# A change to a kernel

A Trainium2 kernel in raw Bass. Each change is traced through the code before it is run; then its result is given, and at the end why.

## The inputs

From the reference program:

~~~python
kernel_name = 'mk_macaron_d1_jaxref_r8_874586'
_drawn_inputs = setup_inputs
def setup_inputs(seed: int=0):
    np.random.seed(seed)
    _w = jnp.asarray
    def _L0_attn_setup():
        import jax, jax.numpy as jnp
        import numpy as np
        B, T, C = (64, 32, 128)
        N_HEAD, HEAD_SIZE, KV_RANK = (16, 64, 128)
        BLOCK_SIZE = 32
        key = jax.random.key(seed)
        ks = jax.random.split(key, 5)
        HD = N_HEAD * HEAD_SIZE
        def init(k, shape):
            fan_in = shape[0]
            bound = 1.0 / np.sqrt(fan_in)
            return jax.random.uniform(k, shape, jnp.float32, -bound, bound)
        return {'x': jax.random.normal(ks[0], (B, T, C), jnp.float32), 'w_kv_down': init(ks[1], (C, KV_RANK)), 'w_kv_up': init(ks[2], (KV_RANK, 2 * HD)), 'w_q': init(ks[3], (C, HD)), 'w_out': init(ks[4], (HD, C))}
    _L0_attn_in = _L0_attn_setup()
    def _L0_ffn_setup():
        import jax, jax.numpy as jnp
        import numpy as np
        D_MODEL = 128
        HIDDEN = 512
        NUM_EXPERTS = 8
        TOP_K = 2
        NUM_SHARED = 2
        def _gelu(x):
            return jax.nn.gelu(x, approximate=False)
        key = jax.random.key(seed)
        ks = jax.random.split(key, 12)
        s = 0.02
        return {'x': jax.random.normal(ks[0], (2, 256, D_MODEL), dtype=jnp.float32), 'rW': jax.random.normal(ks[1], (D_MODEL, NUM_EXPERTS), dtype=jnp.float32) * s, 'rb': jnp.zeros((NUM_EXPERTS,), dtype=jnp.float32), 'W1': jax.random.normal(ks[2], (NUM_EXPERTS, D_MODEL, HIDDEN), dtype=jnp.float32) * s, 'b1': jnp.zeros((NUM_EXPERTS, HIDDEN), dtype=jnp.float32), 'W2': jax.random.normal(ks[3], (NUM_EXPERTS, HIDDEN, D_MODEL), dtype=jnp.float32) * s, 'b2': jnp.zeros((NUM_EXPERTS, D_MODEL), dtype=jnp.float32), 'sW1': jax.random.normal(ks[4], (NUM_SHARED, D_MODEL, HIDDEN), dtype=jnp.float32) * s, 'sb1': jnp.zeros((NUM_SHARED, HIDDEN), dtype=jnp.float32), 'sW2': jax.random.normal(ks[5], (NUM_SHARED, HIDDEN, D_MODEL), dtype=jnp.float32) * s, 'sb2': jnp.zeros((NUM_SHARED, D_MODEL), dtype=jnp.float32)}
    _L0_ffn_in = _L0_ffn_setup()
    _d = {'L0_attn_x': _L0_attn_in['x'], 'L0_attn_w_kv_down': _L0_attn_in['w_kv_down'], 'L0_attn_w_kv_up': _L0_attn_in['w_kv_up'], 'L0_attn_w_q': _L0_attn_in['w_q'], 'L0_attn_w_out': _L0_attn_in['w_out'], 'L0_ffn_rW': _L0_ffn_in['rW'], 'L0_ffn_rb': _L0_ffn_in['rb'], 'L0_ffn_W1': _L0_ffn_in['W1'], 'L0_ffn_b1': _L0_ffn_in['b1'], 'L0_ffn_W2': _L0_ffn_in['W2'], 'L0_ffn_b2': _L0_ffn_in['b2'], 'L0_ffn_sW1': _L0_ffn_in['sW1'], 'L0_ffn_sb1': _L0_ffn_in['sb1'], 'L0_ffn_sW2': _L0_ffn_in['sW2'], 'L0_ffn_sb2': _L0_ffn_in['sb2']}
    _x0 = _d['L0_attn_x']
    _d['L0_attn_x'] = jax.random.normal(jax.random.fold_in(jax.random.key(seed), 1), (1, 2048, 128), dtype=_x0.dtype)
    del _x0
    return _d
def setup_inputs(seed=0):
    import zlib
    import numpy as np
    out = dict(_drawn_inputs(seed))
    spreads = {'L0_ffn_rb': (0.0, 0.1),
     'L0_ffn_b1': (0.0, 0.465),
     'L0_ffn_b2': (0.0, 0.1),
     'L0_ffn_sb1': (0.0, 0.472),
     'L0_ffn_sb2': (0.0, 0.1)}
    factors = {'L0_attn_w_kv_down': 3.661,
     'L0_attn_w_kv_up': 3.688,
     'L0_attn_w_q': 8.0,
     'L0_attn_w_out': 3.715}
    for name, (base, spread) in spreads.items():
        noise = np.random.default_rng([zlib.crc32(name.encode()), seed]).standard_normal(out[name].shape)
        drawn = base * np.exp(spread * noise) if base else spread * noise
        out[name] = jnp.asarray(drawn.astype(out[name].dtype))
    for name, factor in factors.items():
        out[name] = (out[name] * factor).astype(out[name].dtype)
    return out
~~~

## The kernel

This version passes the check below. Parts that the changes do not touch are left out, as marked.

~~~python
from contextlib import ExitStack
import numpy as np
import concourse.bass as bass
from concourse import mybir
F32 = mybir.dt.float32
F32R = mybir.dt.float32r
BF16 = mybir.dt.bfloat16
ALU = mybir.AluOpType
ACT = mybir.ActivationFunctionType
AX = mybir.AxisListType
P = 128
BANK = 512
# ... lines 13 to 15 left out
GQ = BANK // P
# ... lines 17 to 20 left out
def macaron_kernel(nc, x, w_kv_down, w_kv_up, w_q, w_out, rW, rb, W1, b1, W2, b2, sW1, sb1, sW2, sb2, out):
    T, C = x.shape[1], x.shape[2]
    TILES = T // P
    GROUPS = T // BANK
    HD = w_q.shape[1]
    DH = 64
    PAIRS = HD // (2 * DH)
    E, _, HID = W1.shape
    S = sW1.shape[0]
    ALL = E + S
    HT = HID // P
    SCALE = float(DH) ** -0.5
    STEPS = head_steps(TILES)
    NS = len(STEPS)
    CHUNKS = max_chunks(TILES)
# ... lines 36 to 39 left out
    assert C == P and TILES % GQ == 0 and NS % 4 == 0 and TILES * E == P
    UNIT_LAST = [STEPS.index((g, GQ * g + GQ - 1)) for g in range(GROUPS)]
    def unit_ended(n):
        head, s = n // NS, n % NS
        return GROUPS * head + UNIT_LAST.index(s) if s in UNIT_LAST else None
    PIECES = 2 * (T // BANK)
    PROJ = PIECES + T // BANK
# ... lines 47 to 50 left out
    V_STEPS = T // BANK + len(V_SLOTS)
    CHUNK_FROM = {"A": 3, "B": 3}
# ... lines 53 to 56 left out
    with ExitStack() as ctx:
        def sb(name, shape, dt=F32):
            return ctx.enter_context(nc.sbuf_tensor(name, shape, dt))
        def sem(name):
            return ctx.enter_context(nc.semaphore(name))
        bank = [ctx.enter_context(nc.psum_tensor(f"bank{i}", [P, BANK], F32)) for i in range(8)]
# ... lines 63 to 65 left out
        xnT = sb("xnT", [P, T])
        xnT_hi = sb("xnT_hi", [P, T], F32R)
        xnT_lo = sb("xnT_lo", [P, T], F32R)
        qk_stage = sb("qk_stage", [P, 2, T])
# ... lines 70 to 72 left out
        V1 = TILES * (DH + 1)
# ... lines 74 to 80 left out
        hbuf = sb("hbuf", [P, 2 * HT, BANK])
        b1_rows = hbuf[0:ALL * HT, 2 * HT - 1, 0:P]
        b2_rows = hbuf[0:ALL, 2 * HT - 2, 0:P]
        w_all = qk_stage[:].rearrange("p a (b c) -> p (a b) c", c=BANK)
        stat = sb("stat", [P, 6, TILES])
        bn = sb("bn", [P, TILES, 6])
        mean_var = sb("mean_var", [P, TILES, 2])
        gate = sb("gate", [P, 7, TILES, E])
        rev = sb("rev", [P, E])
        wT = latT[0:E, :]
        minus_half = sb("minus_half", [P, TILES])
        euler = sb("euler", [P, TILES])
        ident = sb("ident", [P, P])
        ident_b = sb("ident_b", [P, P], BF16)
        mask_qk = sb("mask_qk", [P, P], BF16)
        mask_kq = sb("mask_kq", [P, P], BF16)
# ... lines 97 to 112 stand in the diff
                  "B": v_B[:, V1:2 * V1].rearrange("p (a d) -> p a d", d=DH + 1)}
        v_stage = hbuf[:, 2:4, :].rearrange("p a (b d) -> p (a b) d", d=DH)
        prob = hbuf[:, 0:2, :]
        oT = hbuf[:, 4:4 + GROUPS, :]
        max_part = sb("max_part", [P, TILES, GROUPS])
        max_q = sb("max_q", [P, TILES])
        max_hi = sb("max_hi", [TILES, P], F32R)
        max_lo = sb("max_lo", [TILES, P], F32R)
        raw = sb("raw", [P, 2, BANK])
        sums = sb("sums", [DH, 2, BANK // DH])
        inv_sums = sb("inv_sums", [DH, 2, BANK // DH])
        inv_row = raw[96:97, :, :]
        inv_all = [w1_lo_flat[0:DH, ALL * HID - BANK:ALL * HID].bitcast(F32),
                   gate[:].rearrange("p a b c -> p (a b c)")[0:DH, 0:BANK]]
        product = raw
        yT = sb("yT", [P, T])
        HALF = {"A": (0, DH), "B": (DH, P)}
        OTHER = {"A": (DH, P), "B": (0, DH)}
        def w2_lo(e):
            if e < W2_KEPT:
                return w2_lo_kept[:, e, :, :]
            at = (e - W2_KEPT) * HID
            return v_B[:, at:at + HID].rearrange("p (h d) -> p h d", d=P)
        RING = 4
        def w1_raw(e):
            return w_all[:, RING + e % 2, :]
        def w2_raw(e):
            return w_all[:, RING + 2 + e % 2, :].rearrange("p (h d) -> p h d", d=P)
        def proj_bank(k):
            return bank[6 + k % 2]
        def max_ring(h, n):
# ... lines 144 to 151 stand in the diff
        w2_loaded = [sem(f"w2_loaded_{e}") for e in range(ALL)]
        pool_step, consts_ready = sem("pool_step"), sem("consts_ready")
        dve_step = sem("dve_step")
        var_ready, rstd_ready, xn_ready = sem("var_ready"), sem("rstd_ready"), sem("xn_ready")
        xnT_mm, xnT_copied, xnT_split = sem("xnT_mm"), sem("xnT_copied"), sem("xnT_split")
        xnT_rounded, prob_split, v_lo_ready = sem("xnT_rounded"), sem("prob_split"), sem("v_lo_ready")
        v_hi_ready, constant_parts = sem("v_hi_ready"), sem("constant_parts")
        w1_hi_ready, w1_lo_ready = sem("w1_hi_ready"), sem("w1_lo_ready")
        w2_hi_ready, w2_lo_ready = sem("w2_hi_ready"), sem("w2_lo_ready")
        w_spread = [sem(f"w_spread_{i}") for i in range(RING)]
        h_split, weighted, ffn_mm, ffn_added = sem("h_split"), sem("weighted"), sem("ffn_mm"), sem("ffn_added")
        gate_mm, gap_ready, gap_exp = sem("gate_mm"), sem("gap_ready"), sem("gap_exp")
        gate_ready, wT_mm, wT_copied = sem("gate_ready"), sem("wT_mm"), sem("wT_copied")
        b1_mm, b1T_ready = sem("b1_mm"), sem("b1T_ready")
        bn_done = sem("bn_done")
        rows_split = sem("rows_split")
        o_copied, sums_spread, inverted = sem("o_copied"), sem("sums_spread"), sem("inverted")
        inv_gathered, inv_spread = sem("inv_gathered"), sem("inv_spread")
        h_mm, gelu_done, y_mm, y_added = sem("h_mm"), sem("gelu_done"), sem("y_mm"), sem("y_added")
        lat_mm, lat_copied = sem("lat_mm"), sem("lat_copied")
        wpair_loaded = sem("wpair_loaded")
        wo_loaded, yT_cleared = sem("wo_loaded"), sem("yT_cleared")
# ... lines 174 to 180 stand in the diff
        CR_GELU, CR_Y, CR_YA, CR_HS = HT, 2, 8, 2 * HT
        CR_ST, CR_PV, CR_O, CR_MX, CR_OP, CR_PS = 2, 4, 2, 2, 1, 2
        UNITS = 2 * GROUPS
        resid_flat = resid[:].rearrange("p a c -> p (a c)")
        x_tok = x.rearrange("o (a p) c -> p (o a) c", p=P)
        out_tok = out.rearrange("o (a p) c -> p (o a) c", p=P)
        block = ctx.enter_context(nc.Block())
        @block.sync
        def _(sp):
            for g in range(GROUPS):
                tiles = slice(g * GQ, g * GQ + GQ)
                sp.dma_start(resid[:, tiles, :], x_tok[:, tiles, :]).then_inc(x_loaded[g], 16)
            sp.dma_start(rw_sb[:], rW).then_inc(small_loaded, 16)
            sp.dma_start(rb_all[:], rb.rearrange("(a e) -> a e", a=1).broadcast_to([P, E])).then_inc(small_loaded, 16)
            sp.dma_start(b1_rows[0:S * HT, :], sb1.rearrange("e (h p) -> (e h) p", p=P)).then_inc(small_loaded, 16)
            sp.dma_start(b1_rows[S * HT:ALL * HT, :], b1.rearrange("e (h p) -> (e h) p", p=P)).then_inc(small_loaded, 16)
# ... lines 197 to 220 left out
            for e in range(ALL):
                load_w1(0, e)
                load_w2(0, e)
                if e == 5:
                    sp.wait_ge(wT_copied, GROUPS)
                if e >= 5:
                    spread_weight(0, 0, e - 3)
            for e in range(ALL - 3, ALL):
                spread_weight(0, 0, e)
            spread_weights(0)
            def load_wpair(pair):
                at = pair * P
                sp.dma_start(wpair[:, 1, :], w_q[:, bass.ds(at, P)]).then_inc(wpair_loaded, 16)
                sp.dma_start(wpair[:, 0, :], w_kv_up[:, bass.ds(at, P)]).then_inc(wpair_loaded, 16)
                sp.dma_start(wpair[:, 2, :], w_kv_up[:, bass.ds(at + HD, P)]).then_inc(wpair_loaded, 16)
            def duplicate(h, n):
# ... lines 237 to 248 stand in the diff
            def spread_inverse(p, u):
                unit = UNITS * p + u
                sp.wait_ge(o_copied, unit + 1 + CR_O)
                sp.dma_start(sums[:, u % 2, :], raw[DH:DH + 1, u % 2, :]).then_inc(sums_spread, 16)
                sp.wait_ge(inverted, unit + 1)
                sp.dma_start(inv_row[:, u % 2, :], inv_sums[:, u % 2, :]).then_inc(inv_gathered, 16)
                sp.wait_ge(inv_gathered, 16 * unit + 16)
# ... lines 256 to 261 stand in the diff
                if not first:
                    spread_inverse(p, -1)
                spread_inverse(p, 0)
                if not first:
                    sp.wait_ge(op_mm, GROUPS * p)
                sp.dma_start(wo_pair[:], w_out[bass.ds(p * P, P), :]).then_inc(wo_loaded, 16)
                duplicate("B", 2 * p + 1)
                spread_inverse(p, 1)
                spread_inverse(p, 2)
                max_rows("B", 2 * p + 1)
                spread_inverse(p, 3)
                spread_inverse(p, 4)
                if not last:
                    duplicate("A", 2 * p + 2)
                spread_inverse(p, 5)
                if last:
                    sp.wait_ge(lo_ready, PIECES * 2 * PAIRS)
                    sp.wait_ge(hi_ready, PIECES * 2 * PAIRS)
                    for e in range(T // HID):
                        load_w1(1, e)
                spread_inverse(p, 6)
                if not last:
                    max_rows("A", 2 * p + 2)
            pair_body(0, first=True)
# ... lines 286 to 289 left out
            for e in range(T // HID, ALL):
# ... lines 291 to 299 left out
            for g in range(GROUPS):
                sp.wait_ge(ffn_added, GROUPS + g + 1)
                tiles = slice(g * GQ, g * GQ + GQ)
                sp.dma_start(out_tok[:, tiles, :], resid[:, tiles, :]).then_inc(out_stored, 16)
            sp.wait_ge(out_stored, 16 * GROUPS)
        @block.gpsimd
        def _(pool):
            pool.memset(ident[:], 0.0).then_inc(pool_step, 1)
            pool.memset(mask_qk[:], 0.0).then_inc(pool_step, 1)
            pool.memset(mask_kq[:], 0.0).then_inc(pool_step, 1)
            pool.memset(minus_half[:], -0.5).then_inc(pool_step, 1)
            pool.wait_ge(pool_step, 4)
            pool.affine_select(out=ident[:], in_=ident[:], compare_op=ALU.not_equal, fill=1.0, base=0,
                               pattern=[[-1, P]], channel_multiplier=1).then_inc(pool_step, 1)
            pool.affine_select(out=mask_qk[:], in_=mask_qk[:], compare_op=ALU.is_ge, fill=NEG, base=0,
                               pattern=[[-1, P]], channel_multiplier=1).then_inc(pool_step, 1)
            pool.affine_select(out=mask_kq[:], in_=mask_kq[:], compare_op=ALU.is_ge, fill=NEG, base=0,
# ... lines 317 to 328 stand in the diff
            pool.tensor_copy(ident_b[:], ident[:]).then_inc(consts_ready, 1)
            def rstd(norm):
                for g in range(GROUPS):
                    tiles = slice(g * GQ, g * GQ + GQ)
                    pool.wait_ge(var_ready, GROUPS * norm + g + 1)
                    pool.tensor_tensor(stat[:, 4, tiles], stat[:, 3, tiles], minus_half[:, tiles], ALU.pow)\
                        .then_inc(rstd_ready, 1)
            def second_choice(f):
                pool.wait_ge(gap_ready, f + 1)
                pool.tensor_tensor(stat[:, 4, :], euler[:], stat[:, 0, :], ALU.pow).then_inc(gap_exp, 1)
            def lo_w1(f, e):
                pool.wait_ge(w1_hi_ready, f * ALL + e + 1)
                pool.tensor_tensor(w1_lo[:, e, :], w1_raw(e), w1_hi[:, e, :].bitcast(F32),
                                   ALU.subtract).then_inc(w1_lo_ready, 1)
            def lo_w2(f, e):
                pool.wait_ge(w2_loaded[e], 16 * f + 16)
                pool.wait_ge(w2_hi_ready, e + 1)
                pool.tensor_tensor(w2_lo(e), w2_raw(e), w2_hi[:, e, :, :].bitcast(F32),
                                   ALU.subtract).then_inc(w2_lo_ready, 1)
            def split_w1(e):
                pool.wait_ge(w1_loaded[e], 32)
                pool.tensor_copy(w1_hi[:, e, :], w1_raw(e)).then_inc(w1_hi_ready, 1)
                lo_w1(1, e)
            rstd(0)
            lo_w1(0, 0)
            lo_w1(0, 1)
            for e in range(ALL):
                lo_w2(0, e)
                if e == 0:
                    second_choice(0)
                if e + 2 < ALL:
# ... lines 360 to 374 stand in the diff
                pool.tensor_tensor(dst[h][o_lo:o_hi, cols], qk_stage[lo:hi, m % 2, cols],
                                   rounded[h][lo:hi, cols].bitcast(F32), ALU.subtract).then_inc(lo_ready, 1)
                pool.wait_ge(lo_ready, PIECES * n + m + 1)
            def split_v_B(p, half):
                tiles = slice(half * TILES // 2, (half + 1) * TILES // 2)
                pool.wait_ge(v_hi_ready, V_STEPS * p + GROUPS + half + 1)
                pool.tensor_tensor(v_lo_0["B"][:, tiles, 0:DH], v_stage[:, tiles, :],
                                   v_hi_one["B"][:, tiles, 0:DH].bitcast(F32), ALU.subtract).then_inc(v_lo_ready, 1)
                pool.wait_ge(v_lo_ready, V_STEPS * p + GROUPS + half + 1)
            def pair_body(p, last=False):
                for m in range(PIECES):
                    split_lo("B", 2 * p + 1, m, p)
                for half in range(len(V_SLOTS)):
                    split_v_B(p, half)
                if not last:
                    for m in range(PIECES):
                        split_lo("A", 2 * p + 2, m, p + 1)
            for m in range(PIECES):
                split_lo("A", 0, m, 0)
# ... lines 394 to 396 left out
            pool.wait_ge(pv_mm, 2 * NS * (PAIRS - 1) + NS + CR_PV)
            for e in range(T // HID):
                split_w1(e)
            rstd(2)
            pool.wait_ge(pv_mm, 2 * NS * PAIRS + CR_PV)
            for e in range(T // HID, ALL):
                split_w1(e)
                if e == T // HID:
# ... lines 405 to 408 left out
        def _(act):
# ... lines 410 to 412 left out
            def copy_xnT(norm, rounded=False, groups=range(GROUPS)):
                for g in groups:
                    cols = slice(g * BANK, (g + 1) * BANK)
                    act.wait_ge(xnT_mm, GROUPS * norm + g + 1)
                    act.activation(xnT[:, cols], bank[g][:], ACT.Copy).then_inc(xnT_copied, 1)
                    if rounded:
                        act.activation(xnT_hi[:, cols], bank[g][:], ACT.Copy).then_inc(xnT_rounded, 1)
            def ffn(f):
                copy_xnT(2 * f, rounded=True)
                act.wait_ge(b1T_ready, 1)
                def group(g, first=False):
                    for e in range(ALL):
                        y_at = (f * GROUPS + g) * ALL + e
                        act.wait_ge(y_mm, y_at - 2 + 1 + CR_Y)
                        for ht in range(HT):
                            at = y_at * HT + ht
                            act.wait_ge(h_mm, at + 1)
                            act.wait_ge(h_split, at - 2 * HT + 1 + CR_HS)
                            act.activation(hbuf[:, e % 2 * HT + ht, :], bank[ht][:], ACT.Gelu,
                                           bias=b1T[:, e, ht:ht + 1])
                            act.activation(h_hi[e % 2][:, ht, :], bank[ht][:], ACT.Gelu,
                                           bias=b1T[:, e, ht:ht + 1]).then_inc(gelu_done, 1)
                        if first and f == 0 and e + W1_AHEAD < ALL:
                            round_w1(e + W1_AHEAD)
                        if first and e in WT_AT:
                            for i in range(2):
                                n = 2 * WT_AT.index(e) + i
                                act.wait_ge(wT_mm, GROUPS * f + n + 1)
                                act.activation(wT[:, n * BANK:(n + 1) * BANK], bank[4 + i][0:E, :], ACT.Copy)\
                                   .then_inc(wT_copied, 1)
                group(0, first=True)
                with act.Fori(1, GROUPS) as g:
                    group(g)
            def round_w1(e):
                act.wait_ge(w1_loaded[e], 16)
                act.activation(w1_hi[:, e, :], w1_raw(e), ACT.Copy).then_inc(w1_hi_ready, 1)
            for e in range(W1_AHEAD):
                round_w1(e)
# ... lines 451 to 457 stand in the diff
                if k < PIECES:
                    lo, hi = HALF["A"]
                    round_piece("A", k, proj_bank(k)[lo:hi, :])
                    act.activation(qk_stage[:, k % 2, k // 2 * BANK:(k // 2 + 1) * BANK], proj_bank(k)[:], ACT.Copy)\
                       .then_inc(staged, 1)
                else:
                    tiles = slice(GQ * (k - PIECES), GQ * (k - PIECES) + GQ)
                    v = proj_bank(k)[:].rearrange("p (a d) -> p a d", a=GQ)
                    act.activation(v_hi_one["A"][:, tiles, 0:DH], v[:, :, 0:DH], ACT.Copy).then_inc(v_hi_ready, 1)
                    act.activation(v_stage[:, tiles, :], v[:, :, DH:P], ACT.Copy).then_inc(staged, 1)
            act.wait_ge(y_added, GROUPS * ALL + CR_YA)
            copy_xnT(1, groups=[0])
            for g in range(GROUPS):
                if g + 1 < GROUPS:
                    copy_xnT(1, groups=[g + 1])
                act.wait_ge(lat_mm, g + 1)
# ... lines 474 to 478 left out
            def round_v(p, half):
                tiles = slice(half * TILES // 2, (half + 1) * TILES // 2)
                act.activation(v_hi_one["B"][:, tiles, 0:DH], v_stage[:, tiles, :], ACT.Copy).then_inc(v_hi_ready, 1)
            def copy_output(p, u):
                unit = UNITS * p + u
                last_step = NS * (u // GROUPS) + UNIT_LAST[u % GROUPS]
                act.wait_ge(pv_mm, 2 * NS * p + last_step + 1 + CR_PV)
                act.wait_ge(normalised, unit - 1 + CR_O)
                act.activation(raw[0:DH + 1, u % 2, :], bank[2 + u % 2][0:DH + 1, :], ACT.Copy).then_inc(o_copied, 1)
            def pair_body(p, first=False, last=False):
                for n in range(2 * NS):
                    s, head = n % NS, n // NS
                    g, j = STEPS[s]
                    at = max(GQ * g, j)
                    width = (GQ * g + GQ - at) * P
                    act.wait_ge(st_mm, 2 * NS * p + n + 1)
                    act.wait_ge(prob_split, 2 * NS * p + n - 2 + 1 + CR_PS)
                    act.activation(prob[:, n % 2, 0:width], bank[n % 2][:, 0:width], ACT.Exp, scale=SCALE)
                    act.wait_ge(pv_mm, 2 * NS * p + n - 4 + 1 + CR_PV)
                    act.activation(prob_hi[:, n % 4, 0:width], bank[n % 2][:, 0:width], ACT.Exp, scale=SCALE)\
                       .then_inc(exp_done, 1)
                    u = unit_ended(n - COPY_LAG)
                    if u is not None and not (first and u < 0):
                        copy_output(p, u)
                    if head == 0 and s < PIECES:
                        lo, hi = HALF["B"]
                        round_piece("B", s, qk_stage[lo:hi, s % 2, s // 2 * BANK:(s // 2 + 1) * BANK])
                    if head == 0 and s in V_SLOTS:
                        if s == V_SLOTS[0]:
                            act.wait_ge(pv_mm, 2 * NS * p + CR_PV)
# ... lines 509 to 515 left out
            pair_body(0, first=True)
# ... lines 517 to 522 left out
        def _(dve):
            step = [0]
            def link(ins):
                step[0] += 1
                ins.then_inc(dve_step, 1)
# ... lines 528 to 530 left out
            def stats(n, g):
                tiles = slice(g * GQ, g * GQ + GQ)
                for t in range(g * GQ, g * GQ + GQ):
                    dve.bn_stats(bn[:, t, :], resid[:, t, :]).then_inc(bn_done, 1)
                for t in range(g * GQ, g * GQ + GQ):
                    dve.wait_ge(bn_done, TILES * n + t + 1)
                    ins = dve.bn_aggr(mean_var[:, t, :], bn[:, t, :])
                link(ins)
                dve.tensor_scalar(stat[:, 3, tiles], mean_var[:, tiles, 1], EPS, None, ALU.add).then_inc(var_ready, 1)
            def apply(n, g):
                dve.wait_ge(rstd_ready, GROUPS * n + g + 1)
                for t in range(g * GQ, g * GQ + GQ):
                    ins = dve.tensor_scalar(xn[:, t, :], resid[:, t, :], mean_var[:, t, 0:1], stat[:, 4, t:t + 1],
                                            ALU.subtract, ALU.mult)
                ins.then_inc(xn_ready, 1)
            def add_back(f, g):
                dve.wait_ge(ffn_mm, GROUPS * f + g + 1)
                part = resid_flat[:, g * BANK:(g + 1) * BANK]
                dve.tensor_tensor(part, bank[g][:], part, ALU.add).then_inc(ffn_added, 1)
                dve.wait_ge(ffn_added, GROUPS * f + g + 1)
            def ffn(f):
                for g in range(GROUPS):
                    cols = slice(g * BANK, (g + 1) * BANK)
                    dve.wait_ge(xnT_copied, GROUPS * 2 * f + g + 1)
                    dve.wait_ge(xnT_rounded, GROUPS * f + g + 1)
                    ins = dve.tensor_tensor(xnT_lo[:, cols], xnT[:, cols], xnT_hi[:, cols].bitcast(F32), ALU.subtract)
                ins.then_inc(xnT_split, 1)
# ... lines 558 to 563 left out
                group(0, f, first=True)
# ... lines 565 to 594 left out
            def weigh_output(g, e, f):
# ... lines 596 to 602 left out
                if e < S:
                    ins = dve.tensor_scalar(product[:, e % 2, :], y, bias, 0.5 / S, ALU.add, ALU.mult)
                else:
# ... lines 606 to 608 left out
                    ins = dve.scalar_tensor_tensor(out=product[:, e % 2, :], in0=y, scalar=bias,
                                                   in1=w_all[:, slot, :], op0=ALU.add, op1=ALU.mult)
                ins.then_inc(weighted, 1)
# ... lines 612 to 614 left out
            def group(g, f, first=False):
                for e in range(ALL):
                    y_at = (f * GROUPS + g) * ALL + e
                    dve.wait_ge(y_mm, y_at - 2 + 1 + CR_Y)
                    for ht in range(HT):
                        dve.wait_ge(gelu_done, y_at * HT + ht + 1 + CR_GELU)
                        dve.tensor_tensor(h_lo[e % 2][:, ht, :], hbuf[:, e % 2 * HT + ht, :],
                                          h_hi[e % 2][:, ht, :].bitcast(F32), ALU.subtract).then_inc(h_split, 1)
                    if first and f == 0 and e + 1 < ALL:
                        round_w2(e + 1)
                    if first and e == 0:
# ... lines 626 to 628 left out
                    elif not first:
# ... lines 630 to 654 left out
            def reduce_chunk(h, n, c):
                i, part = CHUNKS[c]
                width = min(BANK, (i + 1) * P - part * BANK)
                dve.wait_ge(mx_mm, MU * n + c + 1)
                ring = max_ring(h, n)
                dve.reduce_max(max_part[:, i, part:part + 1], bank[ring[c % len(ring)]][:, 0:width], axis=AX.X)\
# ... lines 661 to 664 left out
            def split_rows(h, n, first=False):
                src = bank[4][0:TILES, 0:P]
                dve.wait_ge(mx_mm, MU * n + NC + 1)
                if not first:
                    dve.wait_ge(rows_loaded, 32 * n)
                dve.tensor_copy(max_hi[:], src).then_inc(rows_split, 1)
                dve.wait_ge(rows_split, n + 1)
                dve.tensor_tensor(max_lo[:], src, max_hi[:].bitcast(F32), ALU.subtract).then_inc(mx_read, 1)
                dve.wait_ge(mx_read, MU * n + MU + CR_MX)
                dve.sem_inc(rows_ready, 1)
            def invert(p, u):
                unit = UNITS * p + u
                dve.wait_ge(sums_spread, 16 * unit + 16)
                if not (isinstance(p, int) and unit < 2):
                    dve.wait_ge(inv_gathered, 16 * (unit - 1))
                dve.reciprocal(inv_sums[:, u % 2, :], sums[:, u % 2, :]).then_inc(inverted, 1)
            def normalise(p, u):
                unit, g = UNITS * p + u, u % GROUPS
                lo, hi = HALF["AB"[u // GROUPS % 2]]
                dve.wait_ge(inv_spread, 16 * unit + 16)
                if not (isinstance(p, int) and p == 0) and 0 <= u < GROUPS:
                    dve.wait_ge(op_mm, GROUPS * (p - 1) + g + 1)
                dve.tensor_tensor(oT[lo:hi, g, :], raw[0:DH, u % 2, :], inv_all[u % 2][:], ALU.mult)\
                   .then_inc(normalised, 1)
            def add_projected(p, g):
                dve.wait_ge(op_mm, GROUPS * p + g + 1)
                dve.wait_ge(op_added, GROUPS * p + g + CR_OP)
                part = yT[:, g * BANK:(g + 1) * BANK]
                dve.tensor_tensor(part, bank[7][:], part, ALU.add).then_inc(op_added, 1)
            def return_group(g):
                dve.wait_ge(returned_mm, g + 1)
                part = resid_flat[:, g * BANK:(g + 1) * BANK]
                dve.tensor_tensor(part, bank[4 + g % 2][:], part, ALU.add).then_inc(returned, 1)
            def split_v_A(pair, i):
                tiles = slice(GQ * i, GQ * i + GQ)
                v = proj_bank(PIECES + i)[:].rearrange("p (a d) -> p a d", a=GQ)[:, :, 0:DH]
                dve.wait_ge(v_hi_ready, V_STEPS * pair + i + 1)
                dve.wait_ge(staged, PROJ * pair + PIECES + i + 1)
                dve.tensor_tensor(v_lo_0["A"][:, tiles, 0:DH], v, v_hi_one["A"][:, tiles, 0:DH].bitcast(F32),
                                  ALU.subtract).then_inc(v_lo_ready, 1)
            def split_prob(p, n):
                g, j = STEPS[n % NS]
                width = (GQ * g + GQ - max(GQ * g, j)) * P
                dve.wait_ge(exp_done, 2 * NS * p + n + 1 + CR_ST)
                dve.wait_ge(pv_mm, 2 * NS * p + n - 2 + 1 + CR_PV)
                dve.tensor_tensor(prob_lo[:, n % 2, 0:width], prob[:, n % 2, 0:width],
                                  prob_hi[:, n % 4, 0:width].bitcast(F32), ALU.subtract).then_inc(prob_split, 1)
            for g in range(GROUPS):
                for c in chunks_of(g):
                    reduce_chunk("A", 0, c)
# ... lines 715 to 718 left out
            split_rows("A", 0, first=True)
            def pair_body(p, first=False, last=False):
                for n in range(2 * NS):
                    s, head = n % NS, n // NS
                    here, nxt = "AB"[head], "BA"[head]
                    number = 2 * p + 1 + head
                    if not (first and n == 0):
# ... lines 726 to 737 left out
                    if u is not None and not (first and u < 0):
                        invert(p, u)
                    u = unit_ended(n - NORM_LAG)
                    if u is not None and not (first and u < 0):
                        normalise(p, u)
                    u = unit_ended(n - PROJECT_LAG - 1)
                    if u is not None and u < 0 and not first:
# ... lines 745 to 750 left out
            pair_body(0, first=True)
# ... lines 752 to 772 left out
        def _(pe):
            pe.sem_inc(y_mm, CR_Y)
            pe.sem_inc(pv_mm, CR_PV)
            def three_pass(dst, l_hi, l_lo, r_hi, r_lo):
                pe.matmul(dst, l_hi, r_hi, start=True, stop=False)
                pe.matmul(dst, l_hi, r_lo, start=False, stop=False)
                return pe.matmul(dst, l_lo, r_hi, start=False, stop=True)
# ... lines 780 to 782 left out
            def gates(f, g):
                pe.wait_ge(xnT_copied, GROUPS * 2 * f + g + 1)
                for t in range(g * GQ, g * GQ + GQ):
                    ins = pe.matmul(bank[4][:, t * E:(t + 1) * E], xnT[:, t * P:(t + 1) * P], rw_sb[:],
                                    start=True, stop=True)
                if g == GROUPS - 1:
                    ins.then_inc(gate_mm, 1)
            def transpose_xn(n, groups=range(GROUPS)):
                for g in groups:
                    pe.wait_ge(xn_ready, GROUPS * n + g + 1)
                    for t in range(GQ):
                        ins = pe.transpose(bank[g][:, t * P:(t + 1) * P], xn[:, g * GQ + t, :], ident[:])
                    ins.then_inc(xnT_mm, 1)
            def ffn(f):
# ... lines 797 to 812 left out
                def second_layer(g, e):
# ... lines 814 to 818 left out
                    dst = bank[6 + e % 2][:]
                    for ht in range(HT):
                        hi, lo = h_hi[e % 2][:, ht, :], h_lo[e % 2][:, ht, :]
                        pe.matmul(dst, w2_hi[:, e, ht, :], hi, start=ht == 0, stop=False)
                        pe.matmul(dst, w2_hi[:, e, ht, :], lo, start=False, stop=False)
                        ins = pe.matmul(dst, w2_lo(e)[:, ht, :], hi, start=False, stop=ht == HT - 1)
                    ins.then_inc(y_mm, 1)
                def group(g, first=False):
                    x_hi = xnT_hi[:, bass.ds(g * BANK, BANK)]
                    x_lo = xnT_lo[:, bass.ds(g * BANK, BANK)]
                    for e in range(ALL):
                        pe.wait_ge(w1_lo_ready, f * ALL + e + 1)
                        for ht in range(HT):
                            at = ((f * GROUPS + g) * ALL + e) * HT + ht
                            pe.wait_ge(gelu_done, at - HT + 1 + CR_GELU)
                            cols = slice(ht * P, (ht + 1) * P)
# ... lines 835 to 838 left out
                        elif not first:
                            second_layer(g - 1, ALL - 1)
                        if first and e in WT_AT:
                            pe.wait_ge(gate_ready, f + 1)
                            for i in range(2):
# ... lines 844 to 846 left out
                                for t in range(GQ):
                                    ins = pe.transpose(bank[4 + i][0:E, t * P:(t + 1) * P],
                                                       gate[:, 6, n * GQ + t, :], ident[:])
                                ins.then_inc(wT_mm, 1)
                group(0, first=True)
# ... lines 852 to 855 left out
                for g in range(GROUPS):
                    pe.wait_ge(y_added, (f * GROUPS + g + 1) * ALL + CR_YA)
                    for t in range(GQ):
                        tile = g * GQ + t
                        ins = pe.transpose(bank[g][:, t * P:(t + 1) * P], yT[:, tile * P:(tile + 1) * P], ident[:])
                    ins.then_inc(ffn_mm, 1)
# ... lines 862 to 864 left out
            def project(pair, k):
                if k == 0:
                    pe.wait_ge(wpair_loaded, 48 * pair + 48)
                if k >= 2:
                    pe.wait_ge(staged, PROJ * pair + k - 1)
                if k >= PIECES + 2:
                    pe.wait_ge(v_lo_ready, V_STEPS * pair + k - PIECES - 1)
                if k == 1 and not (isinstance(pair, int) and pair == 0):
                    pe.wait_ge(op_added, GROUPS * (pair - 1) + CR_OP)
                if k == 0 and not (isinstance(pair, int) and pair == 0):
                    pe.wait_ge(staged, PROJ * pair)
                    pe.wait_ge(mx_read, MU * 2 * pair + CR_MX)
                if k < PIECES:
                    src = latT if k % 2 == 0 else xnT
                    pe.matmul(proj_bank(k)[:], wpair[:, k % 2, :], src[:, k // 2 * BANK:(k // 2 + 1) * BANK],
                              start=True, stop=True).then_inc(proj_mm, 1)
                else:
                    for t in range(GQ):
                        tile = GQ * (k - PIECES) + t
                        ins = pe.matmul(proj_bank(k)[:, t * P:(t + 1) * P], latT[:, tile * P:(tile + 1) * P],
                                        wpair[:, 2, :], start=True, stop=True)
# ... lines 886 to 904 stand in the diff
            def max_transpose(h, n):
                pe.wait_ge(max_ready, n + 1)
# ... lines 907 to 912 stand in the diff
                pe.wait_ge(xnT_copied, GROUPS + g + 1)
                pe.matmul(bank[g][:], wdown[:], xnT[:, g * BANK:(g + 1) * BANK], start=True, stop=True)\
                  .then_inc(lat_mm, 1)
                if g >= 2:
                    for c in chunks_of(g - 2):
                        max_chunk("A", 0, c)
                pe.wait_ge(lat_copied, g + 1)
                project(0, 2 * g)
                project(0, 2 * g + 1)
            for g in range(GROUPS - 2, GROUPS):
                for c in chunks_of(g):
                    max_chunk("A", 0, c)
# ... lines 925 to 931 stand in the diff
                g, j = STEPS[s]
                at = max(GQ * g, j)
                width = (GQ * g + GQ - at) * P
                keys, queries = slice(j * P, (j + 1) * P), slice(at * P, at * P + width)
                diagonal = j >= GQ * g
                dst = bank[n % 2]
                if s == 0:
                    number = 2 * p + head
                    pe.wait_ge(lo_ready, PIECES * (number + 1))
# ... lines 941 to 948 stand in the diff
                ins.then_inc(st_mm, 1)
            def weigh(p, n):
                head, s = n // NS, n % NS
                g, j = STEPS[s]
                at = max(GQ * g, j)
                u = GROUPS * head + g
                if j == 0:
                    pe.wait_ge(o_copied, UNITS * p + u - 2 + 1 + CR_O)
                if s == 0:
                    done = GROUPS if head % 2 == 0 else V_STEPS
                    pe.wait_ge(v_lo_ready, V_STEPS * p + done)
                pe.wait_ge(prob_split, 2 * NS * p + n + 1 + CR_PS)
                h = "AB"[head % 2]
                cols = slice(0, (GQ * g + GQ - at) * P)
                dst = bank[2 + u % 2][0:DH + 1, (at - GQ * g) * P:BANK]
                hi, lo = v_hi_one[h][:, j, :], v_lo_0[h][:, j, :]
                pe.matmul(dst, hi, prob_hi[:, n % 4, cols], start=j == 0, stop=False)
                pe.matmul(dst, lo, prob_hi[:, n % 4, cols], start=False, stop=False)
                pe.matmul(dst, hi, prob_lo[:, n % 2, cols], start=False,
# ... lines 968 to 976 left out
            def return_group(g):
# ... lines 978 to 982 left out
                for t in range(GQ):
                    tile = g * GQ + t
                    ins = pe.transpose(bank[4 + g % 2][:, t * P:(t + 1) * P], yT[:, tile * P:(tile + 1) * P], ident[:])
                ins.then_inc(returned_mm, 1)
            def pair_body(p, first=False, last=False):
                for n in range(2 * NS):
                    s, head = n % NS, n // NS
# ... lines 990 to 1000 left out
                    if not (first and n < WEIGH_LAG):
# ... lines 1002 to 1006 left out
                    if u is not None and u < 0 and not first:
# ... lines 1008 to 1013 left out
            pair_body(0, first=True)
# ... lines 1015 to 1043 left out
~~~

## The check

Each version is built for the chip and then run in the instruction-level simulator with its race detector on. The run must end, and the outputs must be finite and agree with the reference within bounds. A version can fail by a data race, a semaphore race, a deadlock, NaN or inf, wrong values, a read of memory that it has not written, or a refusal by the build. The simulator fills memory that was never written with NaN and refuses most reads of bytes that still belong to an earlier tile.

## Change 1, to the kernel above

~~~diff
--- before.py
+++ after.py
@@ -97,16 +97,17 @@
         wdown = sb("wdown", [P, P])
         wpair = sb("wpair", [P, 3, P])
         wo_pair = sb("wo_pair", [P, C])
-        q_hi_m_B, k_lo_1_B = sb("q_hi_m_B", [P, T], F32R), sb("k_lo_1_B", [P, T], F32R)
-        q_both = {"A": xnT_hi, "B": sb("q_both_B", [P, T], F32R)}
+        q_rows_B, k_rows_B = sb("q_rows_B", [P, T], F32R), sb("k_rows_B", [P, T], F32R)
+        q_cross = {"A": xnT_hi, "B": sb("q_cross_B", [P, T], F32R)}
         w1_hi_flat, w1_lo_flat = (w[:].rearrange("p e h -> p (e h)") for w in (w1_hi, w1_lo))
-        q_hi_m = {"A": w1_hi_flat[0:DH + 2, 0:T],
-                  "B": q_hi_m_B[0:DH + 2, :]}
+        q_rows = {"A": w1_hi_flat[0:DH + 3, 0:T], "B": q_rows_B[:]}
+        MAX_AT = {"A": DH + 1, "B": 0}
         prob_hi = w1_hi_flat[:, T:2 * T].rearrange("p (r c) -> p r c", c=BANK)
         prob_lo = w1_hi_flat[:, 2 * T:2 * T + 2 * BANK].rearrange("p (r c) -> p r c", c=BANK)
-        k_hi2 = {"A": xnT_lo, "B": sb("k_hi2_B", [P, T], F32R)}
-        k_lo_1 = {"A": w1_lo_flat[0:DH + 2, 0:T],
-                  "B": k_lo_1_B[0:DH + 2, :]}
+        k_cross = {"A": xnT_lo, "B": sb("k_cross_B", [P, T], F32R)}
+        k_rows = {"A": w1_lo_flat[0:DH + 3, 0:T], "B": k_rows_B[:]}
+        MAX_ROWS = {"A": slice(0, DH + 1), "B": slice(0, P)}
+        SCORE_ROWS = {"A": slice(0, DH + 3), "B": slice(0, P)}
         v_hi_one = {"A": w1_lo_flat[:, T:T + V1].rearrange("p (a d) -> p a d", d=DH + 1),
                     "B": v_B[:, 0:V1].rearrange("p (a d) -> p a d", d=DH + 1)}
         v_lo_0 = {"A": w1_lo_flat[:, T + V1:T + 2 * V1].rearrange("p (a d) -> p a d", d=DH + 1),
@@ -144,8 +145,8 @@
             if isinstance(n, int) and n == 0:
                 return (4, 5, 0, 1)
             return (4, 5) if h == "A" else (4, 5, 6)
-        h_hi = [t[:].rearrange("p (a b) -> p a b", b=BANK) for t in (q_both["B"], k_hi2["B"])]
-        h_lo = [t[:].rearrange("p (a b) -> p a b", b=BANK) for t in (q_hi_m_B, k_lo_1_B)]
+        h_hi = [t[:].rearrange("p (a b) -> p a b", b=BANK) for t in (q_cross["B"], k_cross["B"])]
+        h_lo = [t[:].rearrange("p (a b) -> p a b", b=BANK) for t in (q_rows_B, k_rows_B)]
         x_loaded = [sem(f"x_loaded_{g}") for g in range(GROUPS)]
         small_loaded, out_stored = sem("small_loaded"), sem("out_stored")
         w1_loaded = [sem(f"w1_loaded_{e}") for e in range(ALL)]
@@ -174,7 +175,7 @@
         proj_mm, staged = sem("proj_mm"), sem("staged")
         hi_ready, lo_ready, dup_loaded = sem("hi_ready"), sem("lo_ready"), sem("dup_loaded")
         mx_mm, mx_read, max_ready = sem("mx_mm"), sem("mx_read"), sem("max_ready")
-        rows_ready, rows_loaded = sem("rows_ready"), sem("rows_loaded")
+        rows_ready, rows_loaded, rows_cleared = sem("rows_ready"), sem("rows_loaded"), sem("rows_cleared")
         st_mm, exp_done, pv_mm, normalised = sem("st_mm"), sem("exp_done"), sem("pv_mm"), sem("normalised")
         op_mm, op_added, returned_mm, returned = (
             sem("op_mm"), sem("op_added"), sem("returned_mm"), sem("returned"))
@@ -237,12 +238,16 @@
                 lo, hi = HALF[h]
                 o_lo, o_hi = OTHER[h]
                 sp.wait_ge(hi_ready, PIECES * n + PIECES)
-                sp.dma_start(k_hi2[h][o_lo:o_hi, :].bitcast(F32), k_hi2[h][lo:hi, :].bitcast(F32)).then_inc(dup_loaded, 16)
-                sp.dma_start(q_hi_m[h][0:DH, :].bitcast(F32), q_both[h][lo:hi, :].bitcast(F32)).then_inc(dup_loaded, 16)
+                sp.dma_start(k_cross[h][lo:hi, :].bitcast(F32), k_rows[h][lo:hi, :].bitcast(F32)).then_inc(dup_loaded, 16)
+                sp.dma_start(q_cross[h][o_lo:o_hi, :].bitcast(F32), q_rows[h][lo:hi, :].bitcast(F32)).then_inc(dup_loaded, 16)
+            def clear_rows(p):
+                sp.wait_ge(st_mm, 2 * NS * p)
+                sp.dma_start(q_rows["B"][0:2, :].bitcast(F32), k_rows["B"][2:4, :].bitcast(F32)).then_inc(rows_cleared, 16)
             def max_rows(h, n):
                 sp.wait_ge(rows_ready, n + 1)
-                sp.dma_start(q_hi_m[h][DH:DH + 1, :].bitcast(F32), max_hi[:].bitcast(F32)).then_inc(rows_loaded, 16)
-                sp.dma_start(q_hi_m[h][DH + 1:DH + 2, :].bitcast(F32), max_lo[:].bitcast(F32)).then_inc(rows_loaded, 16)
+                at = MAX_AT[h]
+                sp.dma_start(q_rows[h][at:at + 1, :].bitcast(F32), max_hi[:].bitcast(F32)).then_inc(rows_loaded, 16)
+                sp.dma_start(q_rows[h][at + 1:at + 2, :].bitcast(F32), max_lo[:].bitcast(F32)).then_inc(rows_loaded, 16)
             load_wpair(0)
             duplicate("A", 0)
             max_rows("A", 0)
@@ -256,6 +261,8 @@
                 sp.dma_start(inv_all[u % 2][:], inv_row[:, u % 2:u % 2 + 1, :].broadcast_to([1, DH, BANK]))\
                   .then_inc(inv_spread, 16)
             def pair_body(p, first=False, last=False):
+                if not first:
+                    clear_rows(p)
                 if not last:
                     sp.wait_ge(proj_mm, PROJ * p + PROJ)
                     load_wpair(p + 1)
@@ -317,12 +324,21 @@
                                pattern=[[1, P]], channel_multiplier=-1).then_inc(pool_step, 1)
             pool.memset(euler[:], float(np.e)).then_inc(pool_step, 1)
             pool.wait_ge(pool_step, 8)
-            def surroundings(h, done, signal):
-                for n, (tile, value) in enumerate(((k_lo_1[h][DH:DH + 2, :], -1.0),
-                                                   (v_hi_one[h][:, :, DH:DH + 1], 1.0),
-                                                   (v_lo_0[h][:, :, DH:DH + 1], 0.0))):
-                    pool.memset(tile.bitcast(F32), value).then_inc(signal, 1)
-                    pool.wait_ge(signal, done + n + 1)
+            def row_surroundings_A():
+                pool.wait_ge(rstd_ready, 2 * GROUPS)
+                pool.memset(k_rows["A"][DH:DH + 3, :].bitcast(F32), -1.0).then_inc(constant_parts, 1)
+                pool.memset(q_rows["A"][DH:DH + 3, :].bitcast(F32), 0.0).then_inc(constant_parts, 1)
+                pool.wait_ge(constant_parts, 2)
+            def row_surroundings_B():
+                pool.memset(k_rows["B"][0:DH, :].bitcast(F32), 0.0).then_inc(constant_parts, 1)
+                pool.memset(q_rows["B"][0:DH, :].bitcast(F32), 0.0).then_inc(constant_parts, 1)
+                pool.wait_ge(constant_parts, 4)
+                pool.memset(k_rows["B"][0:2, :].bitcast(F32), -1.0).then_inc(constant_parts, 1)
+                pool.wait_ge(constant_parts, 5)
+            def value_surroundings(h, done):
+                pool.memset(v_hi_one[h][:, :, DH:DH + 1].bitcast(F32), 1.0).then_inc(constant_parts, 1)
+                pool.memset(v_lo_0[h][:, :, DH:DH + 1].bitcast(F32), 0.0).then_inc(constant_parts, 1)
+                pool.wait_ge(constant_parts, done + 2)
             for e in range(E):
                 pool.memset(rev[:, e:e + 1], float(E - e)).then_inc(pool_step, 1)
             pool.wait_ge(pool_step, 8 + E)
@@ -360,15 +376,17 @@
                     lo_w1(0, e + 2)
             rstd(1)
             pool.wait_ge(ffn_mm, GROUPS)
+            row_surroundings_A()
             pool.memset(yT[:], 0.0).then_inc(yT_cleared, 1)
             pool.wait_ge(yT_cleared, 1)
             pool.wait_ge(lat_mm, GROUPS)
-            surroundings("A", 0, constant_parts)
-            surroundings("B", 3, constant_parts)
+            row_surroundings_B()
+            value_surroundings("A", 5)
+            value_surroundings("B", 7)
             def split_lo(h, n, m, pair):
                 lo, hi = HALF[h]
-                o_lo, o_hi = (0, DH) if m % 2 == 0 else OTHER[h]
-                dst, rounded = ((k_lo_1, k_hi2), (q_both, q_both))[m % 2]
+                o_lo, o_hi = (OTHER, HALF)[m % 2][h]
+                dst, rounded = ((k_cross, k_rows), (q_cross, q_rows))[m % 2]
                 cols = slice(m // 2 * BANK, (m // 2 + 1) * BANK)
                 pool.wait_ge(staged, PROJ * pair + m + 1)
                 pool.wait_ge(hi_ready, PIECES * n + m + 1)
@@ -451,7 +469,7 @@
             ffn(0)
             def round_piece(h, m, src):
                 lo, hi = HALF[h]
-                dst = (k_hi2, q_both)[m % 2][h]
+                dst = (k_rows, q_rows)[m % 2][h]
                 act.activation(dst[lo:hi, m // 2 * BANK:(m // 2 + 1) * BANK], src, ACT.Copy).then_inc(hi_ready, 1)
             def stage(pair, k):
                 act.wait_ge(proj_mm, PROJ * pair + k + 1)
@@ -886,19 +904,23 @@
                     ins.then_inc(proj_mm, 1)
             def max_chunk(h, n, c, pair=0):
                 i, part = CHUNKS[c]
-                lo, hi = HALF[h]
+                rows = MAX_ROWS[h]
                 width = min(BANK, (i + 1) * P - part * BANK)
                 diagonal = part == i // GQ
                 ring = max_ring(h, n)
                 dst = bank[ring[c % len(ring)]]
                 if part == 0 and i % GQ == 0:
                     pe.wait_ge(hi_ready, PIECES * n + 2 * (i // GQ) + 2)
+                if h == "B" and c == 0:
+                    pe.wait_ge(constant_parts, 9)
+                    if not (isinstance(pair, int) and pair == 0):
+                        pe.wait_ge(rows_cleared, 16 * pair)
                 if h == "B" and c == 2:
                     pe.wait_ge(staged, PROJ * (pair + 1))
                     pe.wait_ge(v_lo_ready, V_STEPS * pair + GROUPS)
                 pe.wait_ge(mx_read, MU * n + max(c - len(ring) + 1, 0) + CR_MX)
-                ins = pe.matmul(dst[:, 0:width], q_both[h][lo:hi, i * P:(i + 1) * P],
-                                k_hi2[h][lo:hi, part * BANK:part * BANK + width], start=True, stop=not diagonal)
+                ins = pe.matmul(dst[:, 0:width], q_rows[h][rows, i * P:(i + 1) * P],
+                                k_rows[h][rows, part * BANK:part * BANK + width], start=True, stop=not diagonal)
                 if diagonal:
                     ins = pe.matmul(dst[:, width - P:width], ident_b[:], mask_qk[:], start=False, stop=True)
                 ins.then_inc(mx_mm, 1)
@@ -907,6 +929,7 @@
                 pe.wait_ge(mx_read, MU * n + NC + CR_MX)
                 pe.transpose(bank[4][0:TILES, 0:P], max_q[:], ident[:]).then_inc(mx_mm, 1)
             transpose_xn(1, [0])
+            pe.wait_ge(constant_parts, 2)
             for g in range(GROUPS):
                 if g + 1 < GROUPS:
                     transpose_xn(1, [g + 1])
@@ -925,7 +948,7 @@
                 for i in range(2):
                     project(0, PIECES + 2 * (g - GROUPS + 2) + i)
             max_transpose("A", 0)
-            pe.wait_ge(constant_parts, 6)
+            pe.wait_ge(constant_parts, 9)
             def scores(p, n):
                 head, s = n // NS, n % NS
                 h = "AB"[head]
@@ -941,8 +964,9 @@
                     pe.wait_ge(dup_loaded, 32 * number + 32)
                     pe.wait_ge(rows_loaded, 32 * number + 32)
                 pe.wait_ge(exp_done, 2 * NS * p + n - 2 + 1 + CR_ST)
-                pe.matmul(dst[:, 0:width], k_hi2[h][:, keys], q_both[h][:, queries], start=True, stop=False)
-                ins = pe.matmul(dst[:, 0:width], k_lo_1[h][:, keys], q_hi_m[h][:, queries],
+                rows = SCORE_ROWS[h]
+                pe.matmul(dst[:, 0:width], k_rows[h][rows, keys], q_rows[h][rows, queries], start=True, stop=False)
+                ins = pe.matmul(dst[:, 0:width], k_cross[h][:, keys], q_cross[h][:, queries],
                                 start=False, stop=not diagonal)
                 if diagonal:
                     ins = pe.matmul(dst[:, 0:P], ident_b[:], mask_kq[:], start=False, stop=True)
~~~

### Trace

1. The diff, in order.
 - Buffers: `q_rows`, `k_rows`, `q_cross`, `k_cross` replace the old four. A's rows buffers lie in `w1_hi_flat`/`w1_lo_flat` columns 0:2048, partitions 0:67. A's cross buffers are `xnT_hi`/`xnT_lo`. B has four [128, 2048] tensors.
 - `h_hi`/`h_lo` are renamed to match. A semaphore `rows_cleared` is new.
 - SP: `duplicate` copies other halves, `clear_rows` is new, `max_rows` uses `MAX_AT`, and `pair_body` calls `clear_rows` first.
 - Pool: `surroundings` becomes three functions on `constant_parts`; `split_lo` has new targets.
 - ScalarE: `round_piece` writes the rows buffers.
 - PE: `max_chunk` and `scores` take new operands; waits on `constant_parts` 2 and 9 and on `rows_cleared` are added.

2. Space. B had four [128, 2048] tensors and still has four; A only aliases. SBUF is unchanged. One more semaphore leaves the total below the 256 on the core, of which some are reserved.

3. Algebra, head A, `HALF` (0, 64). `round_piece` puts k_hi and q_hi at rows 0:64 of the rows buffers. `split_lo` with m even takes `OTHER`, so k_lo goes to `k_cross[64:128]`; with m odd it takes `HALF`, so q_lo goes to `q_cross[0:64]`. `duplicate` puts k_hi in `k_cross[0:64]` and q_hi in `q_cross[64:128]`. The cross matmul gives k_hi·q_lo + k_lo·q_hi. The rows matmul over 0:67 gives k_hi·q_hi, plus row 64 (-1 times 0), plus rows 65 and 66 (-1 times max_hi and max_lo). That is the old sum.

4. Algebra, head B, `HALF` (64, 128). k_hi and q_hi are at 64:128. k_lo is at `k_cross[0:64]` with q_hi duplicated at `q_cross[0:64]`; k_hi is at `k_cross[64:128]` with q_lo beside it. Rows 0:2 are -1 against the max rows, and rows 2:64 are 0 against 0. Every row of 0:128 has a partner and a writer.

5. Does the max pass see an old maximum? A reads rows 0:65, and row 64 contributes -1·0 while `MAX_AT` 65 leaves it alone. B reads 0:128, including q rows 0:2, which hold the previous pair's maximum after pair 0. In pair 0 they hold the memset's zero. For p >= 1 `clear_rows` copies `k_rows["B"][2:4]`, zero since the B memset, over them. The values are right provided the order holds.

6. Order of the clear. SP waits `st_mm` at 2·NS·p, so all of the previous pair's scores have completed; TensorE matmuls complete in program order per the Trainium skill's TensorE page, so earlier max matmuls are also finished. Those scores themselves waited `rows_loaded` 32·number + 32, so the older max DMA landed. The clear adds 16: pair 1 reaches 16, pair 2 reaches 32, matching `pe.wait_ge(rows_cleared, 16 * pair)` at c == 0. The next B `max_rows` waits `rows_ready`, which follows the max matmuls and hence that PE wait. The Trainium skill's DMA page says only the full increment shows that data landed, and two clears are never in flight together: clear p+1 needs pair p's scores, issued after the wait on clear p. Both sides close.

7. Does the early clear make a cycle? Ahead of it on SP are `spread_inverse(p-1, 6)` and `max_rows("A", 2p)`. The last scores of pair p-1 need exponentials and splits, whose copies and normalisations need units up to 6, already issued. Unit 7 appears as u = -1 in the next pair, since SP handles it there. `max_rows("A", 2p)` hangs on `rows_ready`, the same wait as formerly. Nothing in the clear's condition needs a later SP instruction. PE in pair p can issue A scores before it meets the clear. No cycle.

8. The `pair` argument: calls of `max_chunk` in PE's `pair_body` are left out. The printed waits `PROJ * (pair + 1)` and `V_STEPS * pair + GROUPS` make sense only with the current pair passed; no printed line contradicts that.

9. Pool counts. A: two memsets, to 2. B: two, to 4, a wait at 4, then -1 over rows 0:2, to 5. The wait matters because the wide memset and the narrow one overlap; it closes the overlap. `value_surroundings("A", 5)` reaches 7 and `("B", 7)` reaches 9. PE waits 2 before the A max chunks and 9 before the scores and B max. Pool waits at 2 before issuing more, so count 2 can only mean the A pair.

10. Are the A memsets early? They overwrite `w1_hi`/`w1_lo`, partitions 64:67, after `pool.wait_ge(ffn_mm, GROUPS)`. PE signals that after all FFN matmuls, and it waited `w1_lo_ready`, which covers ScalarE's rounding and Pool's subtracts. `row_surroundings_B` overwrites `h_lo` storage; the same wait covers PE's reads, and `h_split` writes precede those reads. The other columns, `prob_hi` from 2048 and `v_hi_one` from 2048, are disjoint.

11. Does PE's wait at 2 deadlock? Pool needs `rstd(1)` for all four groups. Those need DVE's `stats`, which need `add_back` and `ffn_mm`, all behind PE already. `apply` needs only `rstd_ready`. The DVE loop for norm 1 is among left-out lines; nothing printed ties it to PE's next matmuls. The repeated wait `rstd_ready, 2 * GROUPS` is met by Pool's own four increments after four.

12. First writes of rows 0:64 for A. ScalarE waits `y_added, GROUPS * ALL + CR_YA` before staging, so PE is finished with both w1 buffers. Pool's memset covers partitions 64:67, disjoint. The A max DMA writes rows 65:67 after DVE's `rows_ready`, which follows PE's wait at 2, so it cannot precede the zero memset.

13. Reuse between pairs. `round_piece("B")` runs after ScalarE waits `st_mm` 2·NS·p + 1, so previous B scores are read out; duplicates reading `q_rows` were awaited through `dup_loaded`. For A, staging follows `proj_mm`, and pair p+1's projection in PE order follows head A's scores as with the old buffers. `split_lo` and `duplicate` write disjoint halves: 64:128 against 0:64 in A's `k_cross`, reversed in `q_cross`.

14. The last pair. Pool's `split_w1` for e in 0..3 overwrites columns 0:2048, now including k_hi and q_hi. It waits `pv_mm` at 2·NS·(PAIRS-1) + NS + CR_PV. All head A scores, the max pass and the awaited duplicates precede that. No later A max exists in the last pair.

15. Legality. Contractions of 65, 67 and 128 start at partition 0 on both operands. Pool memsets start at 64 or 0. The DMA into row 65 keeps the former one-partition form, and the clear is two rows to two rows. In the rows and cross buffers, F32R bytes set through `bitcast(F32)` are 0 and -1, exact, or already rounded values.

16. Weighing. No fault was found. The riskiest access is the clear of `q_rows["B"][0:2]`, between the old scores and the new max pass; `sp.wait_ge(st_mm, 2 * NS * p)` and `pe.wait_ge(rows_cleared, 16 * pair)` close it. The residual doubt is in the left-out call sites. The forecast is a pass.

Verdict before the run: it passes the check (chance of passing: 88 in 100).

### Result

The version passed the check. It also gave the right result on a Trainium2 chip.

## Why change 1 passed

A near version failed with a data race:

~~~text
RaceCondition: Serialization hazard (Pool instruction with Q7 core 4 writing SBUF partitions 64-79 then Pool instruction with Q7 core 0 writing SBUF partitions 64-79): the earlier instruction is Pool instruction #51 and engine Pool is only synchronized with Pool instructions through #49 when the current instruction issues; two Q7 cores both reading, or both writing, the same 16 SBUF partitions at the same time can corrupt data and hang the Pool engine (seen on trn2 hardware). Make the Pool engine wait for the earlier instruction's completion before it issues the current one.
Earlier instruction:
[cut]
~~~

From that version to this one:

~~~diff
--- before.py
+++ after.py
@@ -326,4 +326,5 @@
             pool.wait_ge(pool_step, 8)
             def row_surroundings_A():
+                pool.wait_ge(rstd_ready, 2 * GROUPS)
                 pool.memset(k_rows["A"][DH:DH + 3, :].bitcast(F32), -1.0).then_inc(constant_parts, 1)
                 pool.memset(q_rows["A"][DH:DH + 3, :].bitcast(F32), 0.0).then_inc(constant_parts, 1)
~~~

The most fragile place is the change of partition start between Pool instructions. `rstd(1)` ends with `pool.tensor_tensor(stat[:, 4, tiles], ...)`, whose operands start at partition 0, so core 4 writes partitions 64-79. The first memset of `row_surroundings_A` writes `k_rows["A"][DH:DH + 3, :]`, which starts at 64, so there core 0 has 64-79. The bytes differ, but the message's rule is that two cores must not write the same 16 partitions at once.

`pool.wait_ge(ffn_mm, GROUPS)` waits on TensorE and says nothing of the `pow` instructions. The near version lacked only `pool.wait_ge(rstd_ready, 2 * GROUPS)`. Its message reports core 4 then core 0, earlier instruction #51, Pool synchronized only through #49. Instruction #51 is likely the last `pow` of `rstd(1)`. With 4 increments per norm, `rstd_ready` reaches 8 only when all have completed, so the line closes it.

On leaving, `pool.wait_ge(constant_parts, 2)` separates the start-64 memsets from the start-0 `yT` memset. The two A memsets share start 64, hence the same core. In the previous kernel the start-64 memset came after `pool.wait_ge(yT_cleared, 1)`, which protected it.

The trace in hindsight. The forecast was right, but the trace missed the risk that the near version exposes. Steps 9, 10 and 12 tested byte overlap and readers, never which Q7 core has partitions 64-79.

Step 11 is false in "The repeated wait `rstd_ready, 2 * GROUPS`": printed `rstd` waits on `var_ready`, and this is the only printed Pool wait on `rstd_ready`. Its count, four after four, is right at 8, but it was tested only for deadlock.

Steps 3 to 6 hold: the row pairing, the cleared maximum rows and the `rows_cleared` counts of 16 per pair agree with the code. Steps 7, 8, 11 and 13 rested partly on left-out call sites. The pass settles their doubts about order and deadlock for the simulator, and the chip run gave the right result.

To carry over. When a Pool instruction on a slice starting at partition 64 is placed after one starting at partition 0, or the reverse, check for a Pool wait or an explicit drain that shows the earlier instruction complete, even if the two write different tensors.
